# A change to a kernel

A Trainium2 kernel in raw Bass. Each change is traced through the code before it is run; then its result is given, and at the end why.

## The inputs

From the reference program:

~~~python
kernel_name = 'mk_adj_ffn_d1_adj_r2_6ab273'
~~~

The reference program's inputs, by name, type and shape:

~~~text
x: float32 [1354, 256]
adj: float32 [1354, 1354]
L0_gnn_Wq: float32 [256, 256]
L0_gnn_bq: float32 [256]
L0_gnn_Wk: float32 [256, 256]
L0_gnn_bk: float32 [256]
L0_gnn_Wv: float32 [256, 256]
L0_gnn_bv: float32 [256]
L0_ffn_router_w: float32 [256, 8]
L0_ffn_w1: float32 [8, 256, 1024]
L0_ffn_b1: float32 [8, 1024]
L0_ffn_w2: float32 [8, 1024, 256]
L0_ffn_b2: float32 [8, 256]
L0_ffn_gamma: float32 [8, 256]
L0_ffn_beta: float32 [8, 256]
~~~

## The kernel

This version passes the check below. Parts that the changes do not touch are left out, as marked.

~~~python
from contextlib import ExitStack
import numpy as np
import concourse.bass as bass
from concourse import mybir
F32 = mybir.dt.float32
I32 = mybir.dt.int32
F32R = mybir.dt.float32r
U32 = mybir.dt.uint32
BF16 = mybir.dt.bfloat16
ALU = mybir.AluOpType
ACT = mybir.ActivationFunctionType
AX = mybir.AxisListType
P = 128
BANK = 512
LN_EPS = 1e-5
EXPERT_EPS = 1e-6
LEAST = -3.0e38
def block_kernel(nc, x, adj, wqT, wkT, wvT, bias_cols, bv, router_w, w1, b1, w2, norm_rows, out):
    N, D = x.shape
    E, _, F = w1.shape
    K = 2
    T = (N + P - 1) // P
    TAIL = N - (T - 1) * P
    NP = T * P
    DC = D // P
    FC = F // P
    HB = F // BANK
    SLOT_TILES = (K * N + E * (P - 1)) // P
    TK = T * K
    PARTS = 3
    TELL = SLOT_TILES + SLOT_TILES % 2
    ROUTE_STEPS = [(t, min(t + 3, T)) for t in range(0, T, 3)]
    KEY_BANKS = [(b, min(BANK, N - b)) for b in range(0, N, BANK)]
    CHUNKS_PER_BANK = BANK // P
    QK_SCALE = float(D) ** -0.5 / 2
    xf_dram = nc.dram_tensor("xf_rows", (N, D), F32, kind="Internal").ap()
    sum_dram = nc.dram_tensor("sum_rows", (N + P, D), F32, kind="Internal").ap()
    with ExitStack() as ctx:
        arena_at = -(-nc.sbuf_base // 32) * 32
        ctx.enter_context(nc.sbuf_tensor("arena", [P, (nc.sbuf_usable_end - arena_at) // 64 * 64 // 4], F32))
        end = [arena_at]
        start_of = {}
        def place(name, shape, dt=F32, over=None):
            size = -(-int(np.prod(shape[1:])) * (2 if dt == BF16 else 4) // 32) * 32
            if over is None:
                at = end[0]
                end[0] += size
                assert end[0] <= nc.sbuf_usable_end, (name, end[0] - nc.sbuf_usable_end)
            else:
                base, skip = over if isinstance(over, tuple) else (over, 0)
                at = start_of[base] + skip
            start_of[name] = at
            start_of[name + " end"] = at + size
            return nc.alloc_sbuf_tensor_at(name, list(shape), dt, offset=at)
        def chain(base, things):
            made, last = [], base
            for name, shape, dt in things:
                made.append(place(name, shape, dt, over=last))
                last = name + " end"
            return made
        def sem(name):
            return ctx.enter_context(nc.semaphore(name))
        psum = ctx.enter_context(nc.psum_tensor("psum", [P, 8, BANK], F32))
        w2_sb = place("w2_sb", [P, E, FC, D])
        norm_sb = place("norm_sb", [P, E, 3, D])
        x_res = place("x_res", [P, T, D])
        qT = place("qT", [P, DC, NP])
        k_hi = place("k_hi", [P, DC, NP], F32R)
        k_lo = place("k_lo", [P, DC, NP], F32R)
        v_hi = place("v_hi", [P, T, D], F32R)
        v_lo = place("v_lo", [P, T, D], F32R)
        adj_sb = place("adj_sb", [P, 2, N])
# ... lines 73 to 82 left out
        router = place("router", [P, DC, E])
        xn, xnT = chain("prob", [("xn", [P, D], F32), ("xnT", [P, 2, DC, P], F32)])
        assert start_of["xnT end"] <= start_of["prob end"]
        b1_rows, before, ones, member = chain("wqkv", [
            ("b1_rows", [E, F], F32),
            ("before", [P, P], BF16),
            ("ones", [P, P], BF16), ("member", [P, T, E], BF16)])
        assert start_of["member end"] <= start_of["wqkv end"]
        b1_tiles = place("b1_tiles", [P, SLOT_TILES, FC], over="bv_rows")
        assert start_of["b1_tiles end"] <= start_of["bv_rows end"]
        stats = place("stats", [P, 6])
        moments = place("moments", [P, 2])
# ... lines 95 to 105 left out
        row_sum = place("row_sum", [P, 1])
        row_inv = place("row_inv", [P, 1])
        top = place("top", [P, 8])
        top_at = place("top_at", [P, 8], U32)
        best = place("best", [P, T, K])
        best_at = place("best_at", [P, T, K])
        held_dve = place("held_dve", [P, 1])
        held_pool = place("held_pool", [P, 1])
        ident = place("ident", [P, P])
        col = place("col", [P, P])
        part = place("part", [P, 1])
        tile_no = place("tile_no", [P, TELL])
        token_no = place("token_no", [P, T])
        spare = place("spare", [P, 1])
        tile_edges = place("tile_edges", [P, T])
        expert_no = place("expert_no", [P, E])
        order = place("order", [P, E, E])
        lower = place("lower", [P, E, E])
        tile_expert_i = place("tile_expert_i", [P, SLOT_TILES], I32)
        expert_hot = place("expert_hot", [E, SLOT_TILES])
        slot_row = place("slot_row", [P, SLOT_TILES], I32)
        slot_token = place("slot_token", [P, SLOT_TILES], I32)
        slot_gate = place("slot_gate", [P, SLOT_TILES])
        row_now = [place(f"row_now_{u}", [P, 1], I32) for u in range(2)]
        token_now = [place(f"token_now_{u}", [P, 1], I32) for u in range(2)]
        (row_hot, blk_hot, hot, slot_base, slot_pick, slot_f, slot_i, slot_low_i,
         slot_blk_i, slot_low, slot_blk, tile_cmp, tiles_of, start_cmp, block_start, expert_cmp, tile_expert,
         blk_is, slot_tmp, gate_tmp, gates, gate_hi, gate_lo) = chain("qT", [
            ("row_hot", [P, TK, P], F32R),
            ("blk_hot", [P, TK, PARTS, TELL], F32R),
            ("hot", [P, T, K, E], F32), ("slot_base", [P, T, E], F32),
            ("slot_pick", [P, TK, E], F32), ("slot_f", [P, TK], F32), ("slot_i", [P, TK], I32),
            ("slot_low_i", [P, TK], I32), ("slot_blk_i", [P, TK], I32), ("slot_low", [P, TK], F32),
            ("slot_blk", [P, TK], F32), ("tile_cmp", [P, E, T], F32), ("tiles_of", [P, E], F32),
            ("start_cmp", [P, E, E], F32), ("block_start", [P, E], F32),
            ("expert_cmp", [P, SLOT_TILES, E - 1], F32), ("tile_expert", [P, SLOT_TILES], F32),
            ("blk_is", [P, TK, TELL], F32), ("slot_tmp", [P, SLOT_TILES], F32),
            ("gate_tmp", [P, 3, T], F32), ("gates", [P, T, K], F32), ("gate_hi", [P, TK], F32R),
            ("gate_lo", [P, TK], F32)])
        assert start_of["gate_lo end"] <= start_of["v_hi"]
        XB_RING = 4
        x_slot, xT_slot, xb_slot, y_sum, y_mid, y_out = chain("x_res", [
            ("x_slot", [P, 2, D], F32), ("xT_slot", [P, DC, P], F32), ("xb_slot", [P, XB_RING, D], F32),
            ("y_sum", [P, D], F32), ("y_mid", [P, D], F32), ("y_out", [P, 2, D], F32)])
        assert start_of["y_out end"] <= start_of["qT"]
        hT_sb, h_hi_even, h_hi_odd, h_lo_even, h_lo_odd = chain("qT", [
            ("hT_sb", [P, F], F32), ("h_hi_even", [P, FC, P], F32R), ("h_hi_odd", [P, FC, P], F32R),
            ("h_lo_even", [P, FC, P], F32R), ("h_lo_odd", [P, FC, P], F32R)])
        assert start_of["h_lo_odd end"] <= start_of["v_hi"]
        w1_now, w2_hi_even, w2_hi_odd, w2_lo_even, w2_lo_odd = chain("v_hi", [
            ("w1_now", [P, 2, DC, F], F32), ("w2_hi_even", [P, FC, D], F32R), ("w2_hi_odd", [P, FC, D], F32R),
            ("w2_lo_even", [P, FC, D], F32R), ("w2_lo_odd", [P, FC, D], F32R)])
        assert start_of["w2_lo_odd end"] <= start_of["pT_lo end"]
        h_hi, h_lo = (h_hi_even, h_hi_odd), (h_lo_even, h_lo_odd)
        w2_hi, w2_lo = (w2_hi_even, w2_hi_odd), (w2_lo_even, w2_lo_odd)
# ... lines 161 to 204 left out
        xf_ready = sem("xf_ready")
        xfT_done = sem("xfT_done")
        xfT_ready = sem("xfT_ready")
        logits_done = sem("logits_done")
        logit_ready = sem("logit_ready")
        best_ready = sem("best_ready")
        gap_ready = sem("gap_ready")
        gap_exp = sem("gap_exp")
        member_ready = sem("member_ready")
        rank_done = sem("rank_done")
        hot_ready = sem("hot_ready")
        expert_hot_ready = sem("expert_hot_ready")
        experts_ready = sem("experts_ready")
        b1_done = sem("b1_done")
        b1_ready = sem("b1_ready")
        slots_done = sem("slots_done")
        slots_ready = sem("slots_ready")
        token_ready = sem("token_ready")
        xb_ready = sem("xb_ready")
        xT_done = sem("xT_done")
        xT_ready = sem("xT_ready")
        h_done = sem("h_done")
        w2_hi_ready = sem("w2_hi_ready")
        w2_ready = sem("w2_ready")
        h_hi_ready = sem("h_hi_ready")
# ... lines 230 to 243 left out
        relu_step = sem("relu_step")
        pool_step = sem("pool_step")
        block = ctx.enter_context(nc.Block())
        PT_PARTS = []
# ... lines 248 to 252 left out
        PT_BANKS = len(PT_PARTS)
        def turned(bank, at, a, b, rows):
            return psum[0:rows, 3 + bank, at:at + (b - a) * P]
        def chunks(tensor, a, b, rows):
            return tensor[0:rows, a:b, :].rearrange("p j n -> p (j n)")
        def row(a):
            return a.rearrange("p a d -> p (a d)")
        @block.sync
        def _(sp):
# ... lines 262 to 266 left out
            sp.dma_start(bias_qk[:], bias_cols).then_inc(small_loaded, 16)
            sp.dma_start(bv_rows[:, :], bv.rearrange("(a d) -> a d", a=1).broadcast_to((P, D)))\
                .then_inc(small_loaded, 16)
            sp.dma_start(router[:, :, :], router_w.rearrange("(c p) e -> p c e", p=P)).then_inc(small_loaded, 16)
# ... lines 271 to 279 left out
            sp.dma_start(norm_sb[:].rearrange("p e a d -> p (e a d)"), norm_rows.rearrange("(o e) a d -> o (e a d)", o=1)
                         .broadcast_to((P, E * 3 * D))).then_inc(norm_loaded, 16)
            sp.wait_ge(q_done, T)
            sp.dma_start(b1_rows[:], b1).then_inc(b1_loaded, 16)
            def store_tile(t, rows):
                sp.wait_ge(x1_ready, t + 1)
                sp.dma_start(sum_dram[bass.ds(t * P, rows), :], row(x_res[0:rows, bass.ds(t, 1), :]))\
                    .then_inc(x1_stored, 16)
                sp.wait_ge(xf_ready, t + 1)
                sp.dma_start(xf_dram[bass.ds(t * P, rows), :], xf_now[0:rows, :]).then_inc(xf_stored, 16)
            def load_adj(t, u, rows):
                sp.wait_ge(p_ready, t - 1)
                sp.dma_start(adj_sb[0:rows, u, :], adj[bass.ds(t * P, rows), :]).then_inc(adj_loaded[u], 16)
            assert E == T - 3
            with sp.Fori(0, T - 4, 2) as i:
                for u in range(2):
                    load_adj(i + u + 2, u, P)
                    store_tile(i + u, P)
            load_adj(T - 1, (T - 1) % 2, TAIL)
            sp.dma_start(sum_dram[N:N + P, :], x_res[:, 0, :]).then_inc(x1_stored, 16)
            for t in range(T - 3, T):
                store_tile(t, TAIL if t == T - 1 else P)
            def load_w1(i, u):
                e = sp.value_load(tile_expert_i[0:1, bass.ds(i, 1)], min_val=0, max_val=E - 1)
                sp.dma_start(w1_now[:, u:u + 1], w1[bass.ds(e, 1)].rearrange("a (c p) f -> p a c f", p=P))\
                    .then_inc(w1_loaded[u], 16)
            sp.wait_ge(experts_ready, 1)
            sp.wait_ge(pv_done, T)
            load_w1(0, 0)
            load_w1(1, 1)
            sp.wait_ge(h_done, HB)
            load_w1(2, 0)
            with sp.Fori(2, SLOT_TILES - 2, 2) as i:
                for u in range(2):
                    sp.wait_ge(h_done, HB * (i + u))
                    load_w1(i + u + 1, 1 - u)
            sp.wait_ge(sum_added, 16 * SLOT_TILES)
            sp.dma_start(out, sum_dram[0:N, :]).then_inc(out_stored, 16)
            sp.wait_ge(out_stored, 16)
        @block.tensor
        def _(pe):
            def keep_busy(n):
                for _ in range(n):
                    pe.matmul(psum[:, 7, :], ident[:], ident[:].unsqueeze(1).broadcast_to((P, BANK // P, P)),
                              start=True, stop=True)
            pe.wait_ge(consts, 1)
            keep_busy(2)
            def turn_xn(t):
                pe.wait_ge(xn_ready, t + 1)
                for c in range(DC):
                    m = pe.transpose(psum[:, 0, c * P:(c + 1) * P], xn[:, c * P:(c + 1) * P], ident[:])
                m.then_inc(xnT_done, 1)
            def project(t, u):
                pe.wait_ge(xnT_ready, t + 1)
                for w, bank, done in ((1, 1 + u, kv_done), (0, 3 + u, q_done)):
                    if w == 1:
                        for c in range(DC):
                            pe.matmul(psum[:, bank, D:2 * D], xnT[:, u, c, :], wqkv[:, 2, c, :],
                                      start=(c == 0), stop=(c == DC - 1))
                    for o in range(DC):
                        for c in range(DC):
                            m = pe.matmul(psum[:, bank, o * P:(o + 1) * P], wqkv[:, w, c, o * P:(o + 1) * P],
                                          xnT[:, u, c, :], start=(c == 0), stop=(c == DC - 1))
                    m.then_inc(done, 1)
# ... lines 344 to 363 left out
            def scores(t):
                pe.wait_ge(q_ready, t + 1)
                for b, (k0, kn) in enumerate(KEY_BANKS):
                    for c in range(DC):
                        for j, (q, k) in enumerate(((q_hi, k_hi), (q_hi, k_lo), (q_lo, k_hi))):
                            m = pe.matmul(psum[:, b, 0:kn], q[:, c, :], k[:, c, k0:k0 + kn],
                                          start=(c == 0 and j == 0), stop=(c == DC - 1 and j == 2))
                m.then_inc(s_done, 1)
            def turn_probs(t):
                pe.wait_ge(p_ready, t + 1)
                for j in range(T):
                    rows = min(P, N - j * P)
                    a = j % CHUNKS_PER_BANK * P
                    m = pe.transpose(psum[0:rows, 3 + j // CHUNKS_PER_BANK, a:a + P],
                                     prob[:, j * P:j * P + rows], ident[:])
                m.then_inc(pT_done, 1)
            def weigh(p, v, b, first=False, last=False):
                m = None
                for j in range(b * CHUNKS_PER_BANK, min(T, (b + 1) * CHUNKS_PER_BANK)):
                    rows = min(P, N - j * P)
                    m = pe.matmul(psum[:, 6, 0:D], p[0:rows, j, :], v[0:rows, j, :],
                                  start=(first and j == 0), stop=(last and j == T - 1))
                return m
            def weigh_high(t):
                for b in range(PT_BANKS):
                    pe.wait_ge(pT_hi_ready, PT_BANKS * t + b + 1)
                    weigh(pT_hi, v_hi, b, first=True)
                    weigh(pT_hi, v_lo, b)
            def weigh_low(t):
                for b in range(PT_BANKS):
                    pe.wait_ge(pT_lo_ready, PT_BANKS * t + b + 1)
                    m = weigh(pT_lo, v_hi, b, last=True)
                m.then_inc(pv_done, 1)
            def turn_xf(t):
                pe.wait_ge(xf_ready, t + 1)
                for c in range(DC):
                    m = pe.transpose(psum[:, 7, c * P:(c + 1) * P], xf_now[:, c * P:(c + 1) * P], ident[:])
                m.then_inc(xfT_done, 1)
            def logits(t):
                pe.wait_ge(xfT_ready, t + 1)
                for c in range(DC):
                    m = pe.matmul(psum[:, 7, D:D + E], xfT[:, c, :], router[:, c, :],
                                  start=(c == 0), stop=(c == DC - 1))
                m.then_inc(logits_done, 1)
# ... lines 408 to 457 left out
            m.then_inc(slots_done, 1)
            pe.wait_ge(expert_hot_ready, 1)
            pe.wait_ge(b1_loaded, 16)
            for c in range(FC):
# ... lines 462 to 464 left out
            def turn_x(i, u):
                pe.wait_ge(x_gathered[u], 8 * (i - u) + 16)
                for c in range(DC):
                    m = pe.transpose(psum[:, 5, c * P:(c + 1) * P], x_slot[:, u, c * P:(c + 1) * P], ident[:])
                m.then_inc(xT_done, 1)
            def layer1(i, u):
                pe.wait_ge(xT_ready, i + 1)
                pe.wait_ge(w1_loaded[u], 8 * (i - u) + 16)
                for b in range(HB):
                    for f in range(CHUNKS_PER_BANK):
                        at = (b * CHUNKS_PER_BANK + f) * P
                        for c in range(DC):
                            m = pe.matmul(psum[:, 2 * u + b, f * P:(f + 1) * P], w1_now[:, u, c, at:at + P],
                                          xT_slot[:, c, :], start=(c == 0), stop=(c == DC - 1))
                    m.then_inc(h_done, 1)
            def layer2(i, u):
                pe.wait_ge(w2_ready, i + 1)
                pe.wait_ge(h_ready, HB * i + HB)
                for c in range(FC):
                    for j, (h, w) in enumerate(((h_hi, w2_hi), (h_hi, w2_lo), (h_lo, w2_hi))):
                        m = pe.matmul(psum[:, 4 + 2 * u, 0:D], h[u][:, c, :], w[u][:, c, :],
                                      start=(c == 0 and j == 0), stop=(c == FC - 1 and j == 2))
                m.then_inc(z_done, 1)
# ... lines 488 to 506 left out
        def _(dve):
            def hold():
                dve.memset(held_dve[:], 0.0)
            dve.memset(x_res[64:P, T - 1, :], 0.0).then_inc(pad_zeroed, 1)
            dve.memset(minus_half[:], -0.5).then_inc(dve_setup, 1)
            dve.wait_ge(iotas, 1)
            dve.tensor_scalar(ident[:], col[:], part[:, 0:1], None, ALU.is_equal).then_inc(consts, 1)
            def find_moments(t):
                dve.bn_stats(stats[:], row(x_res[:, bass.ds(t, 1), :])).then_inc(moment_step, 1)
                dve.wait_ge(moment_step, 2 * t + 1)
                hold()
                dve.bn_aggr(moments[:], stats[:]).then_inc(moment_step, 1)
                dve.wait_ge(moment_step, 2 * t + 2)
                dve.tensor_scalar(mean[:, bass.ds(t, 1)], moments[:, 0:1], 1.0, None, ALU.mult)
                dve.tensor_scalar(var_eps[:, bass.ds(t, 1)], moments[:, 1:2], LN_EPS, None, ALU.add)\
                    .then_inc(moments_ready, 1)
            def normalise(t):
                dve.wait_ge(rstd_ready, t + 1)
                dve.tensor_scalar(xn[:], row(x_res[:, bass.ds(t, 1), :]), mean[:, bass.ds(t, 1)],
                                  rstd[:, bass.ds(t, 1)], ALU.subtract, ALU.mult).then_inc(xn_ready, 1)
            def take_kv(t):
                kv = psum[:, bass.ds(1 + t % 2, 1), :]
                dve.wait_ge(kv_hi_ready, t + 1)
                for o in range(DC):
                    at = bass.ds(t * P, P)
                    dve.scalar_tensor_tensor(k_lo[:, o, at], row(kv[:, :, o * P:(o + 1) * P]), bias_qk[:, 1, o:o + 1],
                                             k_hi[:, o, at].bitcast(F32), ALU.add, ALU.subtract)
                m = dve.scalar_tensor_tensor(v_lo[:, bass.ds(t, 1), :], kv[:, :, D:2 * D], 1.0,
                                         v_hi[:, bass.ds(t, 1), :].bitcast(F32), ALU.mult, ALU.subtract)
                m.then_inc(kv_ready, 1)
            def take_q(t):
                dve.wait_ge(q_hi_ready, t + 1)
                dve.scalar_tensor_tensor(q_lo[:], qT[:, :, bass.ds(t * P, P)], 1.0, q_hi[:].bitcast(F32),
                                         ALU.mult, ALU.subtract).then_inc(q_ready, 1)
            dve.wait_ge(x0_loaded, 16)
            find_moments(0)
# ... lines 543 to 548 left out
            dve.wait_ge(small_loaded, 48)
            dve.tensor_scalar(q_bias[:], bias_qk[:, 0], QK_SCALE, None, ALU.mult).then_inc(q_bias_ready, 1)
            dve.wait_ge(xnT_done, 2)
            normalise(2)
# ... lines 553 to 568 left out
            dve.memset(ones[:], 1.0)
            dve.tensor_scalar(before[:], col[:], part[:, 0:1], None, ALU.is_gt)
            def take_scores(t, u):
                dve.wait_ge(adj_loaded[u], 8 * (t - u) + 16)
                dve.wait_ge(s_done, t + 1)
                hold()
                dve.tensor_tensor_reduce(adj_sb[:, u, :], psum[:, 0:len(KEY_BANKS), :]
                                         .rearrange("p b n -> p (b n)")[:, 0:N], adj_sb[:, u, :], 2.0, LEAST,
                                         ALU.add, ALU.max, row_max[:]).then_inc(softmax_step, 1)
                dve.wait_ge(softmax_step, t + 1)
                dve.tensor_scalar(neg_max[:], row_max[:], -1.0, None, ALU.mult).then_inc(max_ready, 1)
            def take_probs(t):
                for b, parts in enumerate(PT_PARTS):
                    dve.wait_ge(pT_hi_ready, PT_BANKS * t + b + 1)
                    for bank, at, c0, c1, rows in parts:
                        m = dve.tensor_tensor(chunks(pT_lo, c0, c1, rows), turned(bank, at, c0, c1, rows),
                                              chunks(pT_hi, c0, c1, rows).bitcast(F32), ALU.subtract)
                    m.then_inc(pT_lo_ready, 1)
                dve.reciprocal(row_inv[:], row_sum[:]).then_inc(inv_ready, 1)
            def take_logit(t):
                dve.wait_ge(logits_done, t + 1)
                hold()
                dve.max(top[:], psum[:, 7, D:D + E]).then_inc(top_step, 1)
                dve.wait_ge(top_step, t + 1)
                hold()
                dve.max_index(top_at[:], top[:], psum[:, 7, D:D + E]).then_inc(logit_ready, 1)
                dve.wait_ge(logit_ready, t + 1)
                dve.tensor_scalar(best[:, bass.ds(t, 1), :], top[:, 0:K].unsqueeze(1), 1.0, None, ALU.mult)
                dve.tensor_scalar(best_at[:, bass.ds(t, 1), :], top_at[:, 0:K].unsqueeze(1), 1.0, None, ALU.mult)\
                    .then_inc(best_ready, 1)
            def add_attention(t):
                xt = row(x_res[:, bass.ds(t, 1), :])
                dve.wait_ge(pv_done, t + 1)
                dve.wait_ge(inv_ready, t + 1)
                dve.scalar_tensor_tensor(xt, psum[:, 6, 0:D], row_inv[:, 0:1], xt, ALU.mult, ALU.add)\
                    .then_inc(x1_ready, 1)
                dve.wait_ge(x1_ready, t + 1)
# ... lines 606 to 610 left out
                dve.wait_ge(finish_step, 2 * t + 2)
                dve.tensor_scalar(var2[:], moments2[:, 1:2], LN_EPS, None, ALU.add).then_inc(moments2_ready, 1)
            def norm_x(t, first=False):
                if not first:
                    dve.wait_ge(xfT_done, t)
                    dve.wait_ge(xf_stored, 16 * t)
                dve.wait_ge(rstd2_ready, t + 1)
                dve.tensor_scalar(xf_now[:], row(x_res[:, bass.ds(t, 1), :]), moments2[:, 0:1], rstd2[:, 0:1],
                                  ALU.subtract, ALU.mult).then_inc(xf_ready, 1)
            def attend(t, u, first=False):
                add_attention(t - 1)
                take_probs(t)
                norm_x(t - 1, first)
                take_scores(t + 1, 1 - u)
# ... lines 625 to 629 left out
            take_q(2)
            attend(1, 1, first=True)
            take_q(3)
            take_logit(0)
# ... lines 634 to 649 left out
            take_logit(T - 1)
            steps = [0]
            def link(ins):
                steps[0] += 1
                ins.then_inc(route_step, 1)
                dve.wait_ge(route_step, steps[0])
            dve.wait_ge(best_ready, T)
            dve.wait_ge(routing_consts, 1)
            link(dve.tensor_tensor(hot[:].rearrange("p t k e -> p (t k) e"),
                                   expert_no[:].unsqueeze(1).broadcast_to((P, TK, E)),
                                   best_at[:].rearrange("p t k -> p (t k)").unsqueeze(2).broadcast_to((P, TK, E)),
                                   ALU.is_equal))
            dve.tensor_tensor(member[:], hot[:, :, 0, :], hot[:, :, 1, :], ALU.add).then_inc(member_ready, 1)
            dve.tensor_tensor(gate_tmp[:, 0], best[:, :, 1], best[:, :, 0], ALU.subtract).then_inc(gap_ready, 1)
            dve.wait_ge(gap_exp, 1)
            link(dve.tensor_scalar(gate_tmp[:, 2], gate_tmp[:, 1], 1.0, None, ALU.add))
            link(dve.reciprocal(gates[:, :, 0], gate_tmp[:, 2]))
            link(dve.tensor_tensor(gates[:, :, 1], gate_tmp[:, 1], gates[:, :, 0], ALU.mult))
            gate_flat = gates[:].rearrange("p t k -> p (t k)")
            link(dve.tensor_copy(gate_hi[:], gate_flat))
            dve.tensor_tensor(gate_lo[:], gate_flat, gate_hi[:].bitcast(F32), ALU.subtract)
            dve.wait_ge(rank_done, 1)
            counts = psum[:, 0, T * E:T * E + E].unsqueeze(2).broadcast_to((P, E, T))
            link(dve.tensor_tensor(tile_cmp[:], counts, tile_edges[:].unsqueeze(1).broadcast_to((P, E, T)), ALU.is_gt))
            link(dve.tensor_reduce(tiles_of[:], tile_cmp[:], AX.X, ALU.add))
            link(dve.tensor_tensor(start_cmp[:], lower[:], tiles_of[:].unsqueeze(1).broadcast_to((P, E, E)), ALU.mult))
            link(dve.tensor_reduce(block_start[:], start_cmp[:], AX.X, ALU.add))
            link(dve.tensor_tensor(expert_cmp[:], tile_no[:, 0:SLOT_TILES].unsqueeze(2)
                                   .broadcast_to((P, SLOT_TILES, E - 1)),
                                   block_start[:, 1:E].unsqueeze(1).broadcast_to((P, SLOT_TILES, E - 1)),
                                   ALU.is_ge))
            link(dve.tensor_reduce(tile_expert[:], expert_cmp[:], AX.X, ALU.add))
            dve.tensor_scalar(expert_hot[:], tile_expert[0:E, :], part[0:E, 0:1], None, ALU.is_equal)\
                .then_inc(expert_hot_ready, 1)
            dve.tensor_copy(tile_expert_i[:], tile_expert[:]).then_inc(experts_ready, 1)
            link(dve.scalar_tensor_tensor(slot_base[:], block_start[:].unsqueeze(1).broadcast_to((P, T, E)), float(P),
                                          psum[:, 0, 0:T * E].rearrange("p (t e) -> p t e", e=E),
                                          ALU.mult, ALU.add))
            for k in range(K):
                m = dve.tensor_tensor(slot_pick[:].rearrange("p (t k) e -> p t k e", k=K)[:, :, k, :],
                                      hot[:, :, k, :], slot_base[:], ALU.mult)
            link(m)
            link(dve.tensor_reduce(slot_f[:], slot_pick[:], AX.X, ALU.add))
            link(dve.tensor_copy(slot_i[:], slot_f[:]))
            dve.tensor_scalar(slot_low_i[:], slot_i[:], P - 1, None, ALU.bitwise_and)
            link(dve.tensor_scalar(slot_blk_i[:], slot_i[:], P.bit_length() - 1, None, ALU.logical_shift_right))
            dve.tensor_copy(slot_low[:], slot_low_i[:])
            link(dve.tensor_copy(slot_blk[:], slot_blk_i[:]))
            for t0, t1 in ROUTE_STEPS:
                a0, a1 = t0 * K, t1 * K
                shape = (P, a1 - a0, TELL)
                link(dve.tensor_tensor(blk_is[:, a0:a1], tile_no[:].unsqueeze(1).broadcast_to(shape),
                                       slot_blk[:, a0:a1].unsqueeze(2).broadcast_to(shape), ALU.is_equal))
                for k in range(K):
                    dve.tensor_tensor(blk_hot[:].rearrange("p (t k) c s -> p t k c s", k=K)[:, t0:t1, k, 0],
                                      blk_is[:].rearrange("p (t k) s -> p t k s", k=K)[:, t0:t1, k],
                                      token_no[:, t0:t1].unsqueeze(2).broadcast_to((P, t1 - t0, TELL)), ALU.mult)
                dve.tensor_tensor(blk_hot[:, a0:a1, 1], blk_is[:, a0:a1],
                                  gate_hi[:, a0:a1].bitcast(F32).unsqueeze(2).broadcast_to(shape), ALU.mult)
                dve.tensor_tensor(blk_hot[:, a0:a1, 2], blk_is[:, a0:a1],
                                  gate_lo[:, a0:a1].unsqueeze(2).broadcast_to(shape), ALU.mult)
                dve.tensor_tensor(row_hot[:, a0:a1], col[:].unsqueeze(1).broadcast_to((P, a1 - a0, P)),
                                  slot_low[:, a0:a1].unsqueeze(2).broadcast_to((P, a1 - a0, P)), ALU.is_equal)\
                    .then_inc(hot_ready, 1)
            dve.wait_ge(slots_done, 1)
            found = psum[:, 1, 0:SLOT_TILES]
            dve.tensor_scalar(slot_token[:], found, -1.0, 0.0, ALU.add, ALU.max).then_inc(slots_ready, 1)
            link(dve.tensor_scalar(slot_tmp[:], found, 0.0, spare[:, 0:1], ALU.is_equal, ALU.mult))
            dve.scalar_tensor_tensor(slot_row[:], found, -1.0, slot_tmp[:], ALU.add, ALU.max)
            dve.tensor_reduce(slot_gate[:], psum[:, 1, TELL:3 * TELL].rearrange("p (c s) -> p s c", c=2)
                              [:, 0:SLOT_TILES, :], AX.X, ALU.add).then_inc(slots_ready, 1)
            def expert_of(i):
                return dve.value_load(tile_expert_i[0:1, bass.ds(i, 1)], min_val=0, max_val=E - 1)
            def find_y_moments(i, u, e):
                dve.wait_ge(xb_ready, i + 1)
                dve.wait_ge(z_done, i + 1)
                dve.tensor_tensor(y_sum[:], psum[:, 4 + 2 * u, 0:D], row(xb_slot[:, bass.ds(i % XB_RING, 1), :]), ALU.add)\
                    .then_inc(z_read, 1)
                dve.wait_ge(z_read, i + 1)
# ... lines 729 to 732 left out
                dve.wait_ge(y_step, 4 * i + 2)
                dve.tensor_scalar(var2[:], moments2[:, 1:2], EXPERT_EPS, None, ALU.add).then_inc(y_moments, 1)
                dve.scalar_tensor_tensor(y_mid[:], y_sum[:], moments2[:, 0:1],
                                         row(norm_sb[:, bass.ds(e, 1), 1, :]),
                                         ALU.subtract, ALU.mult).then_inc(y_step, 1)
            def finish_y(i, u, e):
                dve.wait_ge(y_step, 4 * i + 3)
                dve.wait_ge(y_rstd, i + 1)
                dve.scalar_tensor_tensor(y_mid[:], y_mid[:], rstd2[:, 0:1],
                                         row(norm_sb[:, bass.ds(e, 1), 2, :]),
                                         ALU.mult, ALU.add).then_inc(y_step, 1)
                dve.wait_ge(y_step, 4 * i + 4)
                dve.tensor_scalar(y_out[:, u], y_mid[:], slot_gate[:, bass.ds(i, 1)], None, ALU.mult)\
                    .then_inc(y_ready, 1)
            dve.wait_ge(b1_done, 1)
            dve.tensor_copy(b1_tiles[:].rearrange("p i c -> p c i"),
                            psum[:, 2, 0:FC * SLOT_TILES].rearrange("p (c i) -> p c i", c=FC)).then_inc(b1_ready, 1)
            def split_w2(i, u, e, b):
                if b == 0:
                    dve.wait_ge(w2_hi_ready, i + 1)
                cs = slice(b * CHUNKS_PER_BANK, (b + 1) * CHUNKS_PER_BANK)
                m = dve.tensor_tensor(w2_lo[u][:, cs, :].rearrange("p c d -> p (c d)"),
                                      w2_sb[:, bass.ds(e, 1), cs, :].rearrange("p e c d -> p (e c d)"),
                                      w2_hi[u][:, cs, :].rearrange("p c d -> p (c d)").bitcast(F32), ALU.subtract)
                if b == HB - 1:
                    m.then_inc(w2_ready, 1)
            def split_h(i, u, b):
                dve.wait_ge(h_hi_ready, HB * i + b + 1)
                at = slice(b * BANK, (b + 1) * BANK)
                dve.tensor_tensor(h_lo[u][:].rearrange("p c n -> p (c n)")[:, at], hT_sb[:, at],
                                  h_hi[u][:].rearrange("p c n -> p (c n)")[:, at].bitcast(F32), ALU.subtract)\
                    .then_inc(h_ready, 1)
            def step(i, u, finish=True, first=False, last=False):
                e = expert_of(i)
                if finish:
                    e_before = expert_of(i - 2)
                    find_y_moments(i - 2, u, e_before)
                split_w2(i, u, e, 0)
                if finish and not last:
                    if not first:
                        dve.wait_ge(sum_added, 16 * i - 48)
                    finish_y(i - 2, u, e_before)
                split_h(i, u, 0)
                split_w2(i, u, e, 1)
                split_h(i, u, 1)
                if last:
                    dve.wait_ge(sum_added, 16 * i - 48)
                    finish_y(i - 2, u, e_before)
            dve.wait_ge(norm_loaded, 16)
            step(0, 0, finish=False)
            step(1, 1, finish=False)
            step(2, 0, first=True)
            step(3, 1, first=True)
            with dve.Fori(4, SLOT_TILES - 2, 2) as i:
                step(i, 0)
                step(i + 1, 1)
            last = SLOT_TILES - 1
            step(last, 0, last=True)
            for i in (last - 1, last):
                e = expert_of(i)
                find_y_moments(i, i % 2, e)
                dve.wait_ge(sum_added, 16 * (i - 1))
                finish_y(i, i % 2, e)
        @block.scalar
        def _(act):
            def take_xnT(t, u):
                act.wait_ge(xnT_done, t + 1)
                act.activation(xnT[:, u].rearrange("p c n -> p (c n)"), psum[:, 0, 0:D], ACT.Copy)\
                    .then_inc(xnT_ready, 1)
            def take_kv(t, u):
                act.wait_ge(kv_done, t + 1)
                act.activation(v_hi[:, bass.ds(t, 1), :], psum[:, 1 + u:2 + u, D:2 * D], ACT.Copy)
                for o in range(DC):
                    m = act.activation(k_hi[:, o, bass.ds(t * P, P)], psum[:, 1 + u, o * P:(o + 1) * P],
                                       ACT.Identity, bias=bias_qk[:, 1, o:o + 1])
                m.then_inc(kv_hi_ready, 1)
            def take_queries(t, u):
                act.wait_ge(q_done, t + 1)
                for o in range(DC):
                    m = act.activation(qT[:, o, bass.ds(t * P, P)], psum[:, 3 + u, o * P:(o + 1) * P],
                                       ACT.Identity, bias=q_bias[:, o:o + 1], scale=QK_SCALE)
                m.then_inc(qT_ready, 1)
# ... lines 815 to 829 left out
            act.wait_ge(qT_ready, 1)
            act.activation(q_hi[:], qT[:, :, 0:P], ACT.Copy).then_inc(q_hi_ready, 1)
            take_queries(T - 2, 1)
            take_kv(T - 1, 0)
            take_queries(T - 1, 0)
            def take_q(t):
                act.activation(q_hi[:], qT[:, :, bass.ds(t * P, P)], ACT.Copy).then_inc(q_hi_ready, 1)
            def exponentials(t, u):
                act.wait_ge(max_ready, t + 1)
                act.activation(prob[:], adj_sb[:, u, :], ACT.Exp, bias=neg_max[:, 0:1], accum_out=row_sum[:, 0:1])\
                    .then_inc(p_ready, 1)
            def take_probs(t):
                act.wait_ge(pT_done, t + 1)
                for parts in PT_PARTS:
                    for bank, at, c0, c1, rows in parts:
                        m = act.activation(chunks(pT_hi, c0, c1, rows), turned(bank, at, c0, c1, rows), ACT.Copy)
                    m.then_inc(pT_hi_ready, 1)
            def take_xfT(t):
                act.wait_ge(xfT_done, t + 1)
                act.activation(xfT[:].rearrange("p c n -> p (c n)"), psum[:, 7, 0:D], ACT.Copy)\
                    .then_inc(xfT_ready, 1)
            def attend(t, u, next_q=True):
                take_probs(t)
                if next_q:
                    act.wait_ge(s_done, t + 2)
                    take_q(t + 2)
                take_xfT(t - 1)
                act.wait_ge(inv_ready, t + 1)
                exponentials(t + 1, 1 - u)
# ... lines 859 to 874 left out
            act.wait_ge(gap_ready, 1)
            act.activation(gate_tmp[:, 1], gate_tmp[:, 0], ACT.Exp).then_inc(gap_exp, 1)
            act.wait_ge(experts_ready, 1)
            act.wait_ge(pv_done, T)
            act.wait_ge(w2_loaded, 16 * E)
            def expert_of(i):
                return act.value_load(tile_expert_i[0:1, bass.ds(i, 1)], min_val=0, max_val=E - 1)
            def split_w2(i, u):
                e = expert_of(i)
                act.activation(w2_hi[u][:], w2_sb[:, bass.ds(e, 1)].rearrange("p e c d -> p (e c) d"), ACT.Copy)\
                    .then_inc(w2_hi_ready, 1)
            def take_xT(i):
                act.wait_ge(xT_done, i + 1)
                act.activation(xT_slot[:].rearrange("p c n -> p (c n)"), psum[:, 5, 0:D], ACT.Copy)\
                    .then_inc(xT_ready, 1)
            def take_h(i, u, b):
                act.wait_ge(h_done, HB * i + b + 1)
                bias = row(b1_tiles[:, bass.ds(i, 1), :])
                for f in range(CHUNKS_PER_BANK):
                    c = b * CHUNKS_PER_BANK + f
                    m = act.activation(hT_sb[:, c * P:(c + 1) * P], psum[:, 2 * u + b, f * P:(f + 1) * P],
                                       ACT.Relu, bias=bias[:, c:c + 1])
                m.then_inc(relu_step, 1)
            def split_h(i, u, b):
                act.wait_ge(relu_step, HB * i + b + 1)
                at = slice(b * BANK, (b + 1) * BANK)
                act.activation(h_hi[u][:].rearrange("p c n -> p (c n)")[:, at], hT_sb[:, at], ACT.Copy)\
                    .then_inc(h_hi_ready, 1)
            def step(i, u, first=False, last=False):
                if not (first and i < 2):
                    act.wait_ge(z_done, i - 1)
                if not (first and i == 0):
                    split_w2(i, u)
                    act.wait_ge(h_ready, HB * i)
                take_h(i, u, 0)
                split_h(i, u, 0)
                if first:
                    take_xT(i + 1)
                take_h(i, u, 1)
                if not (first or last):
                    take_xT(i + 1)
                split_h(i, u, 1)
            assert HB == 2 and SLOT_TILES % 2 == 1
            split_w2(0, 0)
            act.wait_ge(slots_ready, 2)
            take_xT(0)
            act.wait_ge(b1_ready, 1)
            step(0, 0, first=True)
            step(1, 1, first=True)
            with act.Fori(2, SLOT_TILES - 2, 2) as i:
                step(i, 0)
                step(i + 1, 1)
            step(SLOT_TILES - 1, 0, last=True)
        @block.gpsimd
        def _(pool):
            def hold():
                pool.tensor_tensor(held_pool[:], minus_half[:, 0:1], minus_half[:, 0:1], ALU.mult)
            def iota(tensor, pattern, base, per_partition):
                return pool.iota(tensor[:], pattern, base=base, channel_multiplier=per_partition,
                                 allow_small_or_imprecise_dtypes=True)
            iota(col, [[1, P]], 0, 0)
            iota(part, [[1, 1]], 0, 1).then_inc(iotas, 1)
            pool.wait_ge(dve_setup, 1)
            with pool.Fori(0, T) as t:
                pool.wait_ge(moments_ready, t + 1)
                pool.tensor_tensor(rstd[:, bass.ds(t, 1)], var_eps[:, bass.ds(t, 1)], minus_half[:, bass.ds(t, 1)],
                                   ALU.pow).then_inc(rstd_ready, 1)
            iota(token_no, [[P, T]], 1, 1)
            iota(spare, [[1, 1]], N, 1)
            iota(tile_no, [[1, TELL]], 0, 0)
            iota(tile_edges, [[P, T]], 0, 0)
            iota(expert_no, [[1, E]], 0, 0)
            iota(order, [[1, E], [-1, E]], 0, 0).then_inc(pool_step, 1)
            pool.wait_ge(pool_step, 1)
            pool.tensor_scalar(lower[:], order[:], 0.0, None, ALU.is_gt).then_inc(routing_consts, 1)
            pool.wait_ge(small_loaded, 48)
            with pool.Fori(0, T) as t:
                pool.wait_ge(xn_ready, t + 1)
                pool.tensor_tensor(x_res[:, bass.ds(t, 1), :], x_res[:, bass.ds(t, 1), :],
                                   bv_rows[:].unsqueeze(1), ALU.add).then_inc(bv_added, 1)
            def rsqrt(t, ready, done):
                pool.wait_ge(ready, t + 1)
                pool.tensor_tensor(rstd2[:], var2[:], minus_half[:, 0:1], ALU.pow).then_inc(done, 1)
            with pool.Fori(0, T) as t:
                rsqrt(t, moments2_ready, rstd2_ready)
            def gather(i, u, first=False):
                tokens = slot_token[:, i:i + 1] if first else token_now[u][:, 0:1]
                if not first:
                    pool.tensor_copy(token_now[u][:], slot_token[:, bass.ds(i, 1)]).then_inc(token_ready, 1)
                    pool.wait_ge(token_ready, i - 1)
                    hold()
                pool.indirect_dma_start(x_slot[:, u], None, xf_dram, bass.IndirectOffsetOnAxis(ap=tokens, axis=0))\
                    .then_inc(x_gathered[u], 16)
            def add_bias(i, u):
                e = pool.value_load(tile_expert_i[0:1, bass.ds(i, 1)], min_val=0, max_val=E - 1)
                pool.wait_ge(xT_done, i + 1)
                pool.tensor_tensor(xb_slot[:, bass.ds(i % XB_RING, 1), :], x_slot[:, u:u + 1],
                                   norm_sb[:, bass.ds(e, 1), 0, :], ALU.add).then_inc(xb_ready, 1)
                pool.wait_ge(xb_ready, i + 1)
            def add_rows(i, u, first=False):
                pool.tensor_copy(row_now[u][:], slot_row[:, bass.ds(i, 1)]).then_inc(index_ready, 1)
                if not first:
                    pool.wait_ge(sum_added, 16 * i)
                pool.wait_ge(index_ready, i + 1)
                pool.wait_ge(y_ready, i + 1)
                hold()
                pool.indirect_dma_start(sum_dram, bass.IndirectOffsetOnAxis(ap=row_now[u][:, 0:1], axis=0),
                                        y_out[:, u], None, compute_op=ALU.add).then_inc(sum_added, 16)
            def step(i, u, prefetch=True, first=False):
                rsqrt(i - 2, y_moments, y_rstd)
                add_bias(i + 1, 1 - u)
                if prefetch:
                    gather(i + 3, 1 - u)
                add_rows(i - 2, u, first)
            pool.wait_ge(xf_stored, 16 * T)
            pool.wait_ge(x1_stored, 16 * (T + 1))
            pool.wait_ge(norm_loaded, 16)
            pool.wait_ge(slots_ready, 1)
            gather(0, 0, first=True)
            gather(1, 1, first=True)
            for i in range(3):
                add_bias(i, i % 2)
                gather(i + 2, i % 2)
            pool.wait_ge(slots_ready, 2)
            step(2, 0, first=True)
            step(3, 1)
            with pool.Fori(4, SLOT_TILES - 4, 2) as i:
                step(i, 0)
                step(i + 1, 1)
            last = SLOT_TILES - 1
            for i in range(last - 2, last):
                step(i, i % 2, prefetch=False)
            for i in range(last - 2, SLOT_TILES):
                rsqrt(i, y_moments, y_rstd)
                add_rows(i, i % 2)
_INS = ["x", "adj", "wqT", "wkT", "wvT", "bias_cols", "bv", "router_w", "w1", "b1", "w2", "norm_rows"]
def kernel(x, adj, L0_gnn_Wq, L0_gnn_bq, L0_gnn_Wk, L0_gnn_bk, L0_gnn_Wv, L0_gnn_bv, L0_ffn_router_w, L0_ffn_w1,
# ... lines 1012 to 1020 left out
    for name in _INS:
        a = np.ascontiguousarray(given[name])
        arrays[name] = a
        args.append(nc.dram_tensor(name, a.shape, mybir.dt.from_np(a.dtype), kind="ExternalInput").ap())
    out = nc.dram_tensor("out", arrays["x"].shape, F32, kind="ExternalOutput").ap()
# ... lines 1026 to 1029 left out
~~~

## The check

Each version is built for the chip and then run in the instruction-level simulator with its race detector on. The run must end, and the outputs must be finite and agree with the reference within bounds. A version can fail by a data race, a semaphore race, a deadlock, NaN or inf, wrong values, a read of memory that it has not written, or a refusal by the build. The simulator fills memory that was never written with NaN and refuses most reads of bytes that still belong to an earlier tile.

## Change 1, to the kernel above

~~~diff
--- before.py
+++ after.py
@@ -115,7 +115,7 @@
         col = place("col", [P, P])
         part = place("part", [P, 1])
         tile_no = place("tile_no", [P, TELL])
-        token_no = place("token_no", [P, T])
+        told = place("told", [P, TK, PARTS])
         spare = place("spare", [P, 1])
         tile_edges = place("tile_edges", [P, T])
         expert_no = place("expert_no", [P, E])
@@ -129,8 +129,8 @@
         row_now = [place(f"row_now_{u}", [P, 1], I32) for u in range(2)]
         token_now = [place(f"token_now_{u}", [P, 1], I32) for u in range(2)]
         (row_hot, blk_hot, hot, slot_base, slot_pick, slot_f, slot_i, slot_low_i,
-         slot_blk_i, slot_low, slot_blk, tile_cmp, tiles_of, start_cmp, block_start, expert_cmp, tile_expert,
-         blk_is, slot_tmp, gate_tmp, gates, gate_hi, gate_lo) = chain("qT", [
+         slot_blk_i, slot_low, slot_blk, tile_cmp, tiles_of, start_cmp, block_start, expert_cmp,
+         blk_is, slot_tmp, gate_tmp, gates, gate_hi) = chain("qT", [
             ("row_hot", [P, TK, P], F32R),
             ("blk_hot", [P, TK, PARTS, TELL], F32R),
             ("hot", [P, T, K, E], F32), ("slot_base", [P, T, E], F32),
@@ -138,11 +138,10 @@
             ("slot_low_i", [P, TK], I32), ("slot_blk_i", [P, TK], I32), ("slot_low", [P, TK], F32),
             ("slot_blk", [P, TK], F32), ("tile_cmp", [P, E, T], F32), ("tiles_of", [P, E], F32),
             ("start_cmp", [P, E, E], F32), ("block_start", [P, E], F32),
-            ("expert_cmp", [P, SLOT_TILES, E - 1], F32), ("tile_expert", [P, SLOT_TILES], F32),
+            ("expert_cmp", [P, SLOT_TILES, E], F32),
             ("blk_is", [P, TK, TELL], F32), ("slot_tmp", [P, SLOT_TILES], F32),
-            ("gate_tmp", [P, 3, T], F32), ("gates", [P, T, K], F32), ("gate_hi", [P, TK], F32R),
-            ("gate_lo", [P, TK], F32)])
-        assert start_of["gate_lo end"] <= start_of["v_hi"]
+            ("gate_tmp", [P, 3, T], F32), ("gates", [P, T, K], F32), ("gate_hi", [P, TK], F32R)])
+        assert start_of["gate_hi end"] <= start_of["v_hi"]
         XB_RING = 4
         x_slot, xT_slot, xb_slot, y_sum, y_mid, y_out = chain("x_res", [
             ("x_slot", [P, 2, D], F32), ("xT_slot", [P, DC, P], F32), ("xb_slot", [P, XB_RING, D], F32),
@@ -214,6 +213,7 @@
         rank_done = sem("rank_done")
         hot_ready = sem("hot_ready")
         expert_hot_ready = sem("expert_hot_ready")
+        started_ready = sem("started_ready")
         experts_ready = sem("experts_ready")
         b1_done = sem("b1_done")
         b1_ready = sem("b1_ready")
@@ -290,7 +290,7 @@
             def load_adj(t, u, rows):
                 sp.wait_ge(p_ready, t - 1)
                 sp.dma_start(adj_sb[0:rows, u, :], adj[bass.ds(t * P, rows), :]).then_inc(adj_loaded[u], 16)
-            assert E == T - 3
+            assert T % 2 == 1
             with sp.Fori(0, T - 4, 2) as i:
                 for u in range(2):
                     load_adj(i + u + 2, u, P)
@@ -666,22 +666,18 @@
             link(dve.reciprocal(gates[:, :, 0], gate_tmp[:, 2]))
             link(dve.tensor_tensor(gates[:, :, 1], gate_tmp[:, 1], gates[:, :, 0], ALU.mult))
             gate_flat = gates[:].rearrange("p t k -> p (t k)")
+            dve.tensor_copy(told[:, :, 1], gate_flat)
             link(dve.tensor_copy(gate_hi[:], gate_flat))
-            dve.tensor_tensor(gate_lo[:], gate_flat, gate_hi[:].bitcast(F32), ALU.subtract)
+            dve.tensor_tensor(told[:, :, 2], gate_flat, gate_hi[:].bitcast(F32), ALU.subtract)
             dve.wait_ge(rank_done, 1)
             counts = psum[:, 0, T * E:T * E + E].unsqueeze(2).broadcast_to((P, E, T))
             link(dve.tensor_tensor(tile_cmp[:], counts, tile_edges[:].unsqueeze(1).broadcast_to((P, E, T)), ALU.is_gt))
             link(dve.tensor_reduce(tiles_of[:], tile_cmp[:], AX.X, ALU.add))
             link(dve.tensor_tensor(start_cmp[:], lower[:], tiles_of[:].unsqueeze(1).broadcast_to((P, E, E)), ALU.mult))
             link(dve.tensor_reduce(block_start[:], start_cmp[:], AX.X, ALU.add))
-            link(dve.tensor_tensor(expert_cmp[:], tile_no[:, 0:SLOT_TILES].unsqueeze(2)
-                                   .broadcast_to((P, SLOT_TILES, E - 1)),
-                                   block_start[:, 1:E].unsqueeze(1).broadcast_to((P, SLOT_TILES, E - 1)),
-                                   ALU.is_ge))
-            link(dve.tensor_reduce(tile_expert[:], expert_cmp[:], AX.X, ALU.add))
-            dve.tensor_scalar(expert_hot[:], tile_expert[0:E, :], part[0:E, 0:1], None, ALU.is_equal)\
-                .then_inc(expert_hot_ready, 1)
-            dve.tensor_copy(tile_expert_i[:], tile_expert[:]).then_inc(experts_ready, 1)
+            dve.tensor_tensor(expert_cmp[:], tile_no[:, 0:SLOT_TILES].unsqueeze(2).broadcast_to((P, SLOT_TILES, E)),
+                              block_start[:].unsqueeze(1).broadcast_to((P, SLOT_TILES, E)), ALU.is_ge)\
+                .then_inc(started_ready, 1)
             link(dve.scalar_tensor_tensor(slot_base[:], block_start[:].unsqueeze(1).broadcast_to((P, T, E)), float(P),
                                           psum[:, 0, 0:T * E].rearrange("p (t e) -> p t e", e=E),
                                           ALU.mult, ALU.add))
@@ -700,14 +696,9 @@
                 shape = (P, a1 - a0, TELL)
                 link(dve.tensor_tensor(blk_is[:, a0:a1], tile_no[:].unsqueeze(1).broadcast_to(shape),
                                        slot_blk[:, a0:a1].unsqueeze(2).broadcast_to(shape), ALU.is_equal))
-                for k in range(K):
-                    dve.tensor_tensor(blk_hot[:].rearrange("p (t k) c s -> p t k c s", k=K)[:, t0:t1, k, 0],
-                                      blk_is[:].rearrange("p (t k) s -> p t k s", k=K)[:, t0:t1, k],
-                                      token_no[:, t0:t1].unsqueeze(2).broadcast_to((P, t1 - t0, TELL)), ALU.mult)
-                dve.tensor_tensor(blk_hot[:, a0:a1, 1], blk_is[:, a0:a1],
-                                  gate_hi[:, a0:a1].bitcast(F32).unsqueeze(2).broadcast_to(shape), ALU.mult)
-                dve.tensor_tensor(blk_hot[:, a0:a1, 2], blk_is[:, a0:a1],
-                                  gate_lo[:, a0:a1].unsqueeze(2).broadcast_to(shape), ALU.mult)
+                shape = (P, a1 - a0, PARTS, TELL)
+                dve.tensor_tensor(blk_hot[:, a0:a1], blk_is[:, a0:a1].unsqueeze(2).broadcast_to(shape),
+                                  told[:, a0:a1].unsqueeze(3).broadcast_to(shape), ALU.mult)
                 dve.tensor_tensor(row_hot[:, a0:a1], col[:].unsqueeze(1).broadcast_to((P, a1 - a0, P)),
                                   slot_low[:, a0:a1].unsqueeze(2).broadcast_to((P, a1 - a0, P)), ALU.is_equal)\
                     .then_inc(hot_ready, 1)
@@ -939,7 +930,8 @@
                 pool.wait_ge(moments_ready, t + 1)
                 pool.tensor_tensor(rstd[:, bass.ds(t, 1)], var_eps[:, bass.ds(t, 1)], minus_half[:, bass.ds(t, 1)],
                                    ALU.pow).then_inc(rstd_ready, 1)
-            iota(token_no, [[P, T]], 1, 1)
+            pool.iota(told[:].rearrange("p (t k) c -> p t k c", k=K)[:, :, :, 0], [[P, T], [0, K]], base=1,
+                      channel_multiplier=1, allow_small_or_imprecise_dtypes=True)
             iota(spare, [[1, 1]], N, 1)
             iota(tile_no, [[1, TELL]], 0, 0)
             iota(tile_edges, [[P, T]], 0, 0)
@@ -957,6 +949,20 @@
                 pool.tensor_tensor(rstd2[:], var2[:], minus_half[:, 0:1], ALU.pow).then_inc(done, 1)
             with pool.Fori(0, T) as t:
                 rsqrt(t, moments2_ready, rstd2_ready)
+            steps = [1]
+            def link(ins):
+                steps[0] += 1
+                ins.then_inc(pool_step, 1)
+                pool.wait_ge(pool_step, steps[0])
+            assert E == 8
+            pool.wait_ge(started_ready, 1)
+            for n in (4, 2, 1):
+                link(pool.tensor_tensor(expert_cmp[:, :, 0:n], expert_cmp[:, :, 0:n], expert_cmp[:, :, n:2 * n],
+                                        ALU.add))
+            count = expert_cmp[:, :, 0:1].rearrange("p i e -> p (i e)")
+            pool.tensor_scalar(tile_expert_i[:], count, -1.0, None, ALU.add).then_inc(experts_ready, 1)
+            pool.tensor_scalar(expert_hot[:], count[0:E], -1.0, part[0:E, 0:1], ALU.add, ALU.is_equal)\
+                .then_inc(expert_hot_ready, 1)
             def gather(i, u, first=False):
                 tokens = slot_token[:, i:i + 1] if first else token_now[u][:, 0:1]
                 if not first:
~~~

### Trace

1. The hunks, in order.
- `token_no` becomes `told [P, TK, PARTS]` in its own space.
- `tile_expert` and `gate_lo` leave the `qT` overlay, and `expert_cmp` grows to `[P, SLOT_TILES, E]`.
- Semaphore `started_ready` is new, and the `T` assertion is altered.
- DVE copies gates into `told[:, :, 1]` and their residue into `told[:, :, 2]`.
- DVE stops after `expert_cmp`. It no longer writes `expert_hot` or `tile_expert_i`.
- One four-dimensional multiply fills `blk_hot`.
- A Pool iota fills `told[..., 0]`.
- Pool sums `expert_cmp` and writes `tile_expert_i` (`experts_ready`), then `expert_hot` (`expert_hot_ready`), with `pool_step` going to 4.

2. Sizes. The old assertion gives E = T - 3. The new one says E = 8, so T = 11 and TK = 22. With SLOT_TILES odd and a tail above 64 rows, SLOT_TILES = 29 and TELL = 30. `expert_cmp` grows by 29·4 = 116 bytes before rounding, and the removed tensors took 128 + 96 bytes. The overlay does not grow. `told` takes 22·3·4 = 264 bytes against 44, a small growth.

3. Overlay lifetime: can the expert phase overwrite `expert_cmp` while Pool still adds? `hT_sb` and the four h buffers take F = 1024 columns each, 5·4096 = 20480 bytes from `qT`. `row_hot` takes 11264, `blk_hot` 7920, `hot` 704 and `slot_base` 352, which gives 20240. `slot_pick` of 704 reaches 20944, and `expert_cmp` lies beyond that. The h buffers never reach it.

4. Values of `told`. The iota pattern `[[P, T], [0, K]]`, base 1, multiplier 1, gives 1 + p + 128t for both k: p = 0, t = 10 gives 1281, as `token_no` did. Parts 1 and 2 used to be `gate_hi` and `gate_lo`. Part 1 is now the unrounded gate, but `blk_is` is 0 or 1 and `blk_hot` is F32R, so the write rounds it exactly as `gate_hi` was rounded. Part 2 still subtracts `gate_hi` after its link. The sum is unchanged.

5. Who writes `told` before its read? The Pool iota precedes the `pool_step` wait and `lower`, whose completion raises `routing_consts`. DVE waits for that before it touches `told`. The two DVE writes precede several `link` waits, and the first `blk_hot` multiply follows those. All three columns are ordered.

6. Operand shapes of the new multiply. For `ROUTE_STEPS[0]`, a0:a1 is 0:6, so output and inputs are `(P, 6, 3, 30)`. `blk_is` has steps 30, 0, 1; `told` has 3, 1, 0; the output is contiguous. That is three free dimensions, which the four-pair operand layout in the Trainium skill's "SBUF — State Buffer" can hold. The last step, t = 9:11, gives `(P, 4, 3, 30)`. The same part order reaches the PE through `blk_hot`, and `row_hot`, issued last, still raises `hot_ready`.

7. Pool arithmetic. `started_ready` comes from DVE after `block_start` is linked. For n = 4, 2, 1 Pool adds halves in place, each element reading its own output position and a disjoint one. Each add is followed by a wait: `pool_step` 2, 3, 4, starting from the existing 1. `block_start[0]` is 0, so column 0 is always 1. Tile 0 has count 1 plus the further experts whose start is 0, and subtracting 1 gives the old sum over experts 1 to 7. Both final operations use that. All operands are SBUF. `count` merges 29 elements of step 8 with a trailing size-1 dimension. A non-unit step survives that merge mathematically; whether the builder accepts it is not printed.

8. Could the new wait close a cycle? Pool reaches it after the T rounds of `moments2_ready`. DVE reaches `expert_cmp` through `best_ready`, `gap_exp` and `rank_done`, and none of these printed sources waits for the new Pool block. Pool then finishes and releases SP, ACT (`experts_ready`) and PE (`expert_hot_ready`). No cycle appears.

9. Readers of `tile_expert_i`, whose writer moved from DVE to Pool. SP and ACT both wait for `experts_ready` before `value_load`. DVE has no such wait: is `expert_of(0)` ordered? DVE first passes `dve.wait_ge(b1_done, 1)`. PE raises that after `pe.wait_ge(expert_hot_ready, 1)`, and Pool raises that one with `expert_hot`, issued after `tile_expert_i`. The Trainium skill's "TensorE: Matmul & The Clock Gate" calls GPSIMD strict FIFO per Q7, and completion needs all eight cores, so finishing `expert_hot` implies that `tile_expert_i` is written. The DVE read is ordered.

10. Pool's own reader is `add_bias(0, 0)`, which begins `e = pool.value_load(tile_expert_i[0:1, bass.ds(i, 1)], ...)`. Its `xT_done` wait comes on the next line, after the load. Is an earlier wait tied to the new `tile_expert_i` write?
- `pool_step` 4 covers the last add, which is issued before that write.
- `xf_stored`, `x1_stored` and `norm_loaded` come from SP's DMAs, issued ahead of SP's `experts_ready` wait.
- `slots_ready` 1 comes from DVE after `slots_done`. PE raises `slots_done` before its printed wait for `expert_hot_ready`, and the DVE slot chain uses `block_start`, `hot` and `slot_base`, none written by the new Pool block.
- `gather(0)` and `gather(1)` with `first=True` issue DMAs and wait for nothing.

None of the five is downstream of the write.

11. Does Pool's queue order close it? The Trainium skill's "GPSIMD Engine Reference" says that completion gates only what waits on the instruction's semaphore. "PSUM — Partial Sum Buffer" adds that the sequencer waits for earlier instructions to be dispatched, not completed. A register load of SBUF can therefore pass an unfinished `tile_expert_i` write. Before the change the wait for `slots_ready` carried this order, because DVE wrote the tensor ahead of many linked operations. Now the edge is gone. In time the write probably lands long before `slots_ready`, so the values may well come out right, but nothing orders the two accesses.

12. Later Pool loads. After the first load, `pool.wait_ge(xT_done, 1)` follows PE's `expert_hot_ready` wait if `turn_x(0)` is issued after it, as the printed order suggests. So i = 1, i = 2 and the middle trips such as i = 14, as well as the last, are covered. Only the load for i = 0 is exposed.

13. Weighing. The layout, values, counts and remaining readers hold. The unclosed access is Pool's first `value_load` of a tensor that Pool has just written, with no completion wait between. Whether the detector treats a register load behind its own engine's write as ordered is the remaining doubt, with the size-1 merge a smaller one. The forecast is a data race on `tile_expert_i`, ahead of any wrong value.

Verdict before the run: it fails with a data race (chance of passing: 37 in 100).

### Result

The version failed with a data race.

~~~text
RaceCondition: Single-core race (core 0)
READ(tile_expert_i_107) without proper synchronization with prior op WRITE(tile_expert_i_107) which is Pool instruction #52, but this READ is only synchronized with Pool instructions through #51.
Prior Instruction I-2887 :  PL TensorScalarPtr wait:S[pool_step]>=4 out=[dt.int32@tile_expert_i_107_set:[[29, 128], [1, 29]]] in=[dt.float32@expert_cmp_131_set:[[232, 128], [8, 29]], -1] op0=AluOpType.add reverse0=False op1=AluOpType.bypass reverse1=False apply_transpose=False is_tensor_scalar_addr=False is_scalar_tensor_tensor=False is_tensor_tensor_scan=False negate_second_output=False  update:S[experts_ready]++1
Current Instruction I-2900 :  PL TensorLoad out=[R[Pool_tmp_load_tile_expert_i_107_2899]] in=[dt.int32@tile_expert_i_107_set:[[29, 1], [1, 1]]] 
~~~

## Trying a fix

Steps 10 and 11 found it: the read is Pool's TensorLoad for `add_bias(0, 0)`, ordered with Pool only through #51, while #52 writes `tile_expert_i` and raises `experts_ready`. The repair must supply a Pool wait for that count before the first load; no later load precedes it.

~~~diff
--- before.py
+++ after.py
@@ -999,4 +999,5 @@
             gather(0, 0, first=True)
             gather(1, 1, first=True)
+            pool.wait_ge(experts_ready, 1)
             for i in range(3):
                 add_bias(i, i % 2)
~~~

`experts_ready` is raised once, by the completed `tile_expert_i` write that Pool issued earlier, so the wait for 1 orders all of Pool's loads after it. It cannot close a cycle, since that write waits only for `pool_step` 4. SP and ACT only wait for the same semaphore. The remaining risk is DVE's load, ordered through `b1_done` and `expert_hot_ready` behind the write: the detector may not credit Pool's queue order for completion there. Chance of passing: 77 in 100.

The patched version passed the check.

The run confirms that Pool's loads are now ordered, and that the detector also accepts DVE's loads, the forecast's open risk, whose order through `b1_done` rests on a left-out line. The patched version was not run on a chip. The patch cures the fault, and both `first=True` gathers are still issued ahead of the wait. It gives up no part of the change. The same wait could stand directly before `gather(0, 0, first=True)`. The count of `experts_ready` is not the only one that can serve, although the try says that the repair must wait for it: `expert_hot_ready` is raised by a Pool instruction queued behind the write, and DVE's loads are ordered through it.

## Why change 1 failed

For a register load behind its own engine's write, an order counts only if a wait or an explicit drain covers the writer's own completion. The Trainium skill's "PSUM — Partial Sum Buffer" gives the rule: sequencer work waits for earlier engine instructions to be dispatched, not completed. Before the change, Pool's `slots_ready` wait covered the load, because DVE wrote the tensor ahead of linked operations.

On a chip the missing order is real, and a stale load could choose the wrong expert's bias row. Actual damage is unclear (not run).

The trace in hindsight. Steps 10 and 11 decided it: they named the first Pool load and found no wait tied to the write. The message bears both out.

Step 3 is false in "which gives 20240" and "reaches 20944". `place` rounds `blk_hot` from 7920 to 7936 bytes, so the true ends are 20256 and 20960. The conclusion stands, since 20480 is still below `expert_cmp`.

The printed operand `[8, 29]` settles step 7's doubt about the size-1 merge, and 29 confirms step 2. Step 13's doubt about the detector is settled too: it does not take a register load behind its own engine's write as ordered.

Step 9 rested on left-out lines for where PE raises `b1_done`. The patched version adds no wait on DVE and passes, which agrees with that step's conclusion. Step 12 stated its left-out point, where `turn_x(0)` is issued, as a condition. Step 8 is false in calling all its sources printed: PE's line that raises `rank_done` is left out. The patched version ran to its end, which agrees with that step's conclusion.

To carry over. When a tensor's writer moves to the engine that also loads it into a register, check that a wait or an explicit drain on this engine covers the write's completion before the first `value_load`, a wait through the write's own semaphore or through one that is raised only after the write has completed. Program order on the queue does not give this, and a wait that covered the old writer need not cover the new one.
